# A change to a kernel

A Trainium2 kernel in raw Bass. Each change is traced through the code before it is run; then its result is given, and at the end why.

## The inputs

The reference program's inputs, by name, type and shape:

~~~text
L0_attn_x: float32 [2, 2048, 256]
L0_attn_W_aiv: float32 [256, 3072]
L0_attn_decay_bias: float32 [1024]
L0_attn_W_mix: float32 [1024, 256]
L0_attn_b_mix: float32 [256]
L0_ffn_router_DE: float32 [256, 8]
L0_ffn_w_in_shared_FD: float32 [512, 256]
L0_ffn_w_out_shared_DF: float32 [256, 512]
L0_ffn_w_swiglu_FD: float32 [512, 256]
L0_ffn_w_in_eDF: float32 [8, 256, 512]
L0_ffn_w_swiglu_eDF: float32 [8, 256, 512]
L0_ffn_w_out_eFD: float32 [8, 512, 256]
L0_c: float32 [2, 256]
L0_wmod: float32 [256, 1536]
L1_attn_Wq: float32 [256, 256]
L1_attn_Wk: float32 [64, 256]
L1_attn_Wv: float32 [64, 256]
L1_attn_Wo: float32 [256, 256]
L1_ffn_wqkv: float32 [2, 256, 1536]
L1_ffn_q_scale: float32 [2, 64]
L1_ffn_k_scale: float32 [2, 64]
L1_ffn_wo: float32 [2, 512, 256]
L1_ffn_ln_g: float32 [2, 256]
L1_ffn_ln_b: float32 [2, 256]
L1_ffn_w1: float32 [2, 256, 1364]
L1_ffn_b1: float32 [2, 1364]
L1_ffn_w2: float32 [2, 682, 256]
L1_ffn_b2: float32 [2, 256]
L1_c: float32 [2, 256]
L1_wmod: float32 [256, 1536]
~~~

## The kernel

This version passes the check below. Parts that the changes do not touch are left out, as marked.

~~~python
from contextlib import ExitStack
import numpy as np
import concourse.bass as bass
from concourse import mybir
F32 = mybir.dt.float32
F32R = mybir.dt.float32r
BF16 = mybir.dt.bfloat16
U32 = mybir.dt.uint32
I32 = mybir.dt.int32
ALU = mybir.AluOpType
ACT = mybir.ActivationFunctionType
AX_X = mybir.AxisListType.X
# ... lines 13 to 18 left out
NT = NB * TPB
# ... lines 20 to 81 left out
class BlockNorm:
    def __init__(self, m, keep, halves, scale, shift, banks=1, sems=None):
        self.banks = banks
        self.nc, self.keep, self.halves, self.scale, self.shift = m.nc, keep, halves, scale, shift
# ... lines 86 to 95 left out
    def normalise(self, dve, it, j=None):
# ... lines 97 to 99 left out
    def statistics(self, dve, it, j=None):
# ... lines 101 to 114 left out
    def scale_rows(self, dve, it, b, j=None, ahead=False):
# ... lines 116 to 124 left out
        for t in range(TB):
            parts = self.halves(b, t, j)
            w = D // len(parts)
            for k, part in enumerate(parts):
                i = nc.vector.tensor_scalar(self.xn[:, b, t, k * w:(k + 1) * w], part, self.rstd[:, b, t:t + 1],
                                            self.nmr[:, b, t:t + 1], ALU.mult, ALU.add)
# ... lines 131 to 139 left out
    def turn(self, pe, it, b, k, bank, first=False):
# ... lines 141 to 165 left out
def gated_recurrence(nc, a, keep):
    x, modf, ident = keep["x"], keep["modf"], keep["ident"]
    XPARTS = ((0, 1), (1, 2), (2, 4), (4, 8))
    with ExitStack() as ctx:
# ... lines 170 to 215 left out
        (s_init, s_gated, s_st, s_mv, s_ln, s_rstd, s_nmr, s_xn, s_tr, s_hT, s_oT, s_back) = (
# ... lines 217 to 237 left out
        with nc.Block() as block:
            @block.sync
            def _(sp):
# ... lines 241 to 244 left out
                def spread_rows(l):
# ... lines 246 to 251 left out
                    sp.dma_start(keep["gates"][:, l, 1], everywhere(3)).then_inc(s_spread, 16)
# ... lines 253 to 255 left out
                    else:
                        sp.dma_start(keep["gates"][:, l, 0], everywhere(0)).then_inc(s_spread, 16)
# ... lines 258 to 377 left out
            def _(dve):
# ... lines 379 to 385 left out
                def columns(l, first, params):
# ... lines 387 to 392 left out
                    nc.vector.tensor_scalar(modf[:, l, first + 1], modf[:, l, first + 1], 1.0, None, ALU.add).then_inc(s_colcp, 1)
                def guard(l, q, part):
# ... lines 395 to 404 left out
                    nc.vector.scalar_tensor_tensor(out=g, in0=sg, scalar=-1.0, in1=sz, op0=ALU.add, op1=ALU.mult
                                                   ).then_inc(s_guard, 1)
                def guarded_rows(l):
# ... lines 408 to 412 left out
                    nc.vector.tensor_scalar(rows[:, 2], rows[:, 2], 1.0, None, ALU.add).then_inc(s_guard, 1)
# ... lines 414 to 420 left out
                def scale_rows(G):
# ... lines 422 to 428 left out
                    for t in range(TB):
                        i = nc.vector.tensor_scalar(xn[:, t], x[:, G * TB + t], rstd[:, t:t + 1], nmr[:, t:t + 1],
                                                    ALU.mult, ALU.add)
                    i.then_inc(s_xn, 1)
                def clamp(s):
# ... lines 434 to 438 left out
                    nc.vector.scalar_tensor_tensor(out=q[:, par], in0=e[:, par, 0], scalar=2.0, in1=e[:, par, 0],
                                                   op0=ALU.add, op1=ALU.mult).then_inc(s_u, 1)
                def decay_products(s):
# ... lines 442 to 444 left out
                    nc.vector.tensor_tensor_scan(flat(cum[:, s % 2]), flat(pace[:, s % 2]), flat(heads[:]), 0.0, ALU.mult,
                                                 ALU.add).then_inc(s_cum, 1)
# ... lines 447 to 469 left out
                def chunk_tables(G):
# ... lines 471 to 478 left out
                    nc.vector.tensor_tensor_scan(flat(c9[:]), flat(c9[:]), flat(in9[:]), 0.0, ALU.mult, ALU.add).then_inc(s_tab, 1)
# ... lines 480 to 492 left out
                def recur(G, c):
# ... lines 494 to 499 left out
                    nc.vector.tensor_tensor_scan(states, flat(dec[:, G % 2, c]), states, 0.0, ALU.mult,
                                                 ALU.add).then_inc(s_state, 1)
# ... lines 502 to 511 left out
                def carry(G, c):
# ... lines 513 to 518 left out
                    if c1 or G1 % NBLK:
                        nc.vector.tensor_tensor(st[:, G1 % 2, c1, :, 0], old[:], new[:], ALU.add).then_inc(s_inc, 1)
                    else:
                        nc.vector.memset(st[:, G1 % 2, c1, :, 0:1], 0.0).then_inc(s_inc, 1)
                def add_half(n):
                    dve.wait_ge(s_back, n + 1)
                    xt = x[:, 2 * n:2 * n + 2]
                    nc.vector.tensor_tensor(xt, pst[:].rearrange("p (t d) -> p t d", d=D), xt, ALU.add).then_inc(s_x, 1)
                def gated_columns():
                    g = modf[:, 0, GATE_A]
                    nc.vector.tensor_scalar(sign[:], g, 0.0, 2.0, ALU.is_ge, ALU.mult)
                    nc.vector.scalar_tensor_tensor(out=gate[:], in0=g, scalar=-1.0, in1=g, op0=ALU.mult,
                                                   op1=ALU.max).then_inc(s_gated, 1)
                    dve.wait_ge(s_gated, 1)
                    nc.vector.tensor_scalar(gate[:], gate[:], 0.25, None, ALU.max).then_inc(s_gated, 1)
                    dve.wait_ge(s_gated, 2)
                    nc.vector.scalar_tensor_tensor(out=gate[:], in0=sign[:], scalar=-1.0, in1=gate[:], op0=ALU.add,
                                                   op1=ALU.mult).then_inc(s_gated, 1)
                    dve.wait_ge(s_gated, 3)
                    dve.wait_ge(s_bm, 16)
                    nc.vector.tensor_tensor(gbias[:].rearrange("p (k b) -> p k b", b=NB),
                                            gate[:].rearrange("p (k b) -> p k b", b=NB),
                                            bmix[:].unsqueeze(2).broadcast_to([P, KD, NB]), ALU.mult).then_inc(s_gated, 1)
# ... lines 542 to 602 left out
            def _(pe):
# ... lines 604 to 674 left out
                pe.wait_ge(s_gated, 4)
# ... lines 676 to 718 left out
def route_tokens(nc, a, keep, t):
# ... lines 720 to 723 left out
    with ExitStack() as ctx:
# ... lines 725 to 736 left out
        before = m.sb("before", [P, P], BF16)
# ... lines 738 to 773 left out
        (s_w, s_shared, s_ones, s_score, s_scorecp, s_top, s_topi, s_topf, s_pick, s_chosen, s_es, s_es1, s_gate, s_rank, s_run,
         s_place, s_placed, s_rowf, s_rowu, s_row, s_hmul, s_h, s_gated, s_pair, s_silu, s_hid, s_out, s_og, s_x,
         s_table, s_settle) = (m.sem(n) for n in names.split())
        ROUTED = TI * 2
        with nc.Block() as block:
# ... lines 779 to 793 left out
            def _(pool):
# ... lines 795 to 797 left out
                for it in range(NBLK):
                    for b in range(NB):
# ... lines 800 to 805 left out
                        nc.gpsimd.tensor_tensor(xn, xn, keep["moe_shift_row"][:, b:b + 1].broadcast_to([P, TB, D]),
                                                ALU.add).then_inc(s_h, 1)
                    pool.wait_ge(s_gated, it + 1)
# ... lines 809 to 815 left out
                    if it + 1 < NBLK:
                        for b in range(NB):
                            pool.wait_ge(s_og, it * NB + b + 1)
                            xt = x[:, it * TB + b * TPB:it * TB + b * TPB + TB]
                            nc.gpsimd.tensor_tensor(xt, xt, og[:, b], ALU.add).then_inc(s_x, 1)
# ... lines 821 to 845 left out
            def _(dve):
# ... lines 847 to 855 left out
                def table_ends():
# ... lines 857 to 861 left out
                    one(nc.vector.tensor_reduce(blocks[:], over[:], AX_X, ALU.add))
                    one(nc.vector.tensor_tensor_scan(end[:], keep["one"][:].broadcast_to([P, EXP]), blocks[:], 0.0,
                                                     ALU.mult, ALU.add))
                def table_blocks():
# ... lines 866 to 869 left out
                    one(nc.vector.tensor_reduce(bexp[:], past[:, 0], AX_X, ALU.add))
                    one(nc.vector.tensor_reduce(brow[:, 0], past[:, 1], AX_X, ALU.add))
                    one(nc.vector.tensor_tensor(brow[:, 1], block_no[:], brow[:, 0], ALU.subtract))
                    one(nc.vector.tensor_scalar(brow[:, 0], brow[:, 1], float(P), None, ALU.mult))
                    one(nc.vector.scalar_tensor_tensor(out=brow[:, 1], in0=bexp[:], scalar=float(REGION), in1=brow[:, 0],
                                                       op0=ALU.mult, op1=ALU.add))
                    one(nc.vector.tensor_copy(t["block_expert"][:], bexp[:]))
                    one(nc.vector.tensor_copy(t["block_row"][:], brow[:, 1]))
                def table_rows():
                    one(nc.vector.tensor_tensor(shift[:, 0], end[:], blocks[:], ALU.subtract))
                    one(nc.vector.scalar_tensor_tensor(out=shift[:, 1], in0=shift[:, 0], scalar=-float(P), in1=region[:],
                                                       op0=ALU.mult, op1=ALU.add))
# ... lines 882 to 890 left out
                    one(nc.vector.tensor_reduce(moved[:], above[:, 1], AX_X, ALU.add))
                    one(nc.vector.tensor_tensor(moved[:], flat, moved[:], ALU.subtract))
                    one(nc.vector.tensor_copy(t["row"][:].rearrange("p i n c -> p (i n c)"), moved[:]))
                def step(it, ahead):
# ... lines 895 to 916 left out
                    nc.vector.tensor_tensor(chosen[:], pick[:, 0], pick[:, 1], ALU.add).then_inc(s_chosen, 1)
                    dve.wait_ge(s_es, u)
                    nc.vector.tensor_scalar(gate[:], gate[:], 1.0, None, ALU.add).then_inc(s_es1, 1)
# ... lines 920 to 926 left out
                    def output(b):
# ... lines 928 to 930 left out
                        nc.vector.tensor_tensor(og[:, b], pso[:], keep["gates"][:, 0, 1, b:b + 1].broadcast_to([P, TB, D]),
                                                ALU.mult).then_inc(s_og, 1)
                    def add_output(b):
                        dve.wait_ge(s_og, it * NB + b + 1)
                        xt = x[:, it * TB + b * TPB:it * TB + b * TPB + TB]
                        nc.vector.tensor_tensor(xt, xt, og[:, b], ALU.add).then_inc(s_x, 1)
# ... lines 937 to 940 left out
                    nc.vector.tensor_tensor(place[:, 0], psr[:, 0:TI * EXP].rearrange("p (t e) -> p t e", e=EXP),
                                            run[:].unsqueeze(1).broadcast_to([P, TI, EXP]), ALU.add).then_inc(s_place, 1)
                    dve.wait_ge(s_place, u)
                    nc.vector.tensor_tensor(run[:], run[:], psr[:, TI * EXP:(TI + 1) * EXP], ALU.add).then_inc(s_run, 1)
# ... lines 945 to 949 left out
                    for c in range(2):
                        i = nc.vector.tensor_reduce(rowf[:, :, c:c + 1], place[:, c], AX_X, ALU.add)
# ... lines 952 to 962 left out
                    i.then_inc(s_gated, 1)
# ... lines 964 to 973 left out
                    if ahead:
                        dve.wait_ge(s_gated, u)
# ... lines 976 to 1050 left out
def run_experts(nc, a, keep, t):
    w_in, w_sw, ident = t["w_in"], t["w_sw"], keep["ident"]
    FIRST, UNROLL = 5, 4
    with ExitStack() as ctx:
# ... lines 1055 to 1069 left out
        s_in = [m.sem(f"rows_in{n}") for n in range(UNROLL)]
# ... lines 1071 to 1080 left out
        with nc.Block() as block:
# ... lines 1082 to 1085 left out
            def _(sp):
                def load(base, k):
                    row = sp.value_load(t["block_row"][0:1, bass.ds(base + k, 1)], min_val=0, max_val=LAST_ROW)
                    sp.dma_start(rows[:, k % UNROLL], t["sorted"][bass.ds(row, P)]).then_inc(s_in[k % UNROLL], 16)
# ... lines 1090 to 1121 left out
                rows_in(0, 1)
                silu(0, 0)
                def step(base, k):
                    hidden(base, k - 1)
                    if not (isinstance(base, int) and k + 1 >= XBLOCKS):
                        rows_in(base, k + 1)
                    silu(base, k)
                pipeline(act, step)
                hidden(0, XBLOCKS - 1)
            @block.vector
            def _(dve):
                def product(base, k):
                    dve.wait_ge(s_silu, base + k + 1)
                    dve.wait_ge(s_sw, base + k + 1)
                    nc.vector.tensor_tensor(hid[:, k % 2], ps[:, k % 2, 1], act_f[:, k % 2], ALU.mult).then_inc(s_hid, 1)
                def result(base, k):
                    dve.wait_ge(s_out, base + k + 1)
                    if k >= UNROLL:
                        dve.wait_ge(s_st[k % UNROLL], base * (16 // UNROLL) + k // UNROLL * 16)
                    nc.vector.tensor_copy(res[:, k % UNROLL], pso[:, 0:D]).then_inc(s_res, 1)
                product(0, 0)
                def step(base, k):
                    product(base, k)
                    result(base, k - 1)
                pipeline(dve, step)
                result(0, XBLOCKS - 1)
            @block.tensor
            def _(pe):
                def turn(base, k):
                    pe.wait_ge(s_in[k % UNROLL], base * (16 // UNROLL) + k // UNROLL * 16 + 16)
                    if k:
                        pe.wait_ge(s_xT, base + k)
                    for c in range(KD):
                        i = nc.tensor.transpose(psx[:, c * P:(c + 1) * P], rows[:, k % UNROLL, c * P:(c + 1) * P], ident[:])
                    i.then_inc(s_turned, 1)
                def up(base, k):
                    e = pe.value_load(t["block_expert"][0:1, bass.ds(base + k, 1)], min_val=0, max_val=EXP)
                    pe.wait_ge(s_xT, base + k + 1)
                    for j, (wt, done) in enumerate(((w_in, s_mid), (w_sw, s_sw))):
                        for c in range(KD):
                            i = nc.tensor.matmul(ps[:, k % 2, j], xT[:, k % 2, c],
                                                 wt[:, bass.ds(e, 1), c].rearrange("p a f -> p (a f)"),
                                                 start=(c == 0), stop=(c == KD - 1))
                        i.then_inc(done, 1)
                def turn_hidden(base, k):
                    pe.wait_ge(s_hid, base + k + 1)
                    for f in range(KF):
                        i = nc.tensor.transpose(psh[:, f * P:(f + 1) * P], hid[:, k % 2, f * P:(f + 1) * P], ident[:])
                    i.then_inc(s_hturned, 1)
                def down(base, k):
                    e = pe.value_load(t["block_expert"][0:1, bass.ds(base + k, 1)], min_val=0, max_val=EXP)
                    pe.wait_ge(s_hidT, base + k + 1)
                    if k:
                        pe.wait_ge(s_res, base + k)
                    else:
                        pe.wait_ge(s_wo, 16 * (EXP + 1))
                    for f in range(KF):
                        i = nc.tensor.matmul(pso[:, 0:D], hidT[:, k % 2, f * P:(f + 1) * P],
                                             w_out[:, bass.ds(e, 1), f].rearrange("p a f -> p (a f)"),
                                             start=(f == 0), stop=(f == KF - 1))
                    i.then_inc(s_out, 1)
                pe.wait_ge(t["w_here"], 16 * 2 * EXP)
                turn(0, 0)
                turn(0, 1)
                up(0, 0)
                def step(base, k):
                    turn_hidden(base, k - 1)
                    if not (isinstance(base, int) and k + 1 >= XBLOCKS):
                        turn(base, k + 1)
                    up(base, k)
                    down(base, k - 1)
                pipeline(pe, step)
                turn_hidden(0, XBLOCKS - 1)
                down(0, XBLOCKS - 1)
    t["route"].release()
def windowed_attention(nc, a, keep):
    x, modf, ident, row, results = keep["x"], keep["modf"], keep["ident"], keep["row"], keep["results"]
    SC = float(AHD) ** -0.5
    RINGS = 3
    TOKENS = 4
# ... lines 1202 to 1207 stand in the diff
        got = m.sb("got", [P, GOT, 2, D])
        total = m.sb("total", [P, 2, D])
        stats = m.sb("stats", [P, 2, 6])
        mv = m.sb("mv", [P, 2, 2])
        lnv = m.sb("lnv", [P, 2])
        rstd = m.sb("rstd", [P, 2])
        nmr = m.sb("nmr", [P, 2])
        xn = m.sb("xn", [P, 2, D])
        hT = m.sb("hT", [P, 2, KD, P])
        wqkv = m.sb("wqkv", [P, KD, QKV])
        wo = m.sb("wo", [P, AG // 2, D])
        wog = m.sb("wog", [P, NB, AG // 2, D])
        kT = m.sb("kT", [P, NT, P])
        v = m.sb("v", [P, NT, AKV, 2, AHD])
        q = m.sb("q", [P, RINGS, AG, P])
        qm = m.sb("qm", [P, 2, AG, P])
        qtok = m.sb("qtok", [P, TOKENS, AG, AKV, 32])
        ktok = m.sb("ktok", [P, 2, AKV, 32])
        pT = m.sb("pT", [P, PARTS, AG * P])
        raw = m.sb("raw", [P, AG * P])
        masked = m.sb("masked", [P, 2, 2, 3 * P])
        around = m.sb("around", [P, 3 * P])
        inverse = m.sb("inverse", [P, AG * P])
        sums = m.sb("sums", [P, AG * P])
        oT = m.sb("oT", [P, AG, P])
        pss = m.ps("pss", [P, PLAIN, 512])
        pst = m.ps("pst", [P, TURNED, 512])
        pso = m.ps("pso", [P, 512])
        psm = m.ps("psm", [P, 512])
        (s_w, s_pad, s_wog, s_sum, s_gated, s_in, s_st, s_mv, s_ln, s_rstd, s_nmr, s_xn, s_tr, s_hT, s_proj, s_qtok, s_ktok, s_qp, s_q, s_kp,
         s_k, s_v, s_zero, s_s, s_top, s_tt, s_qm, s_sT, s_e, s_cut, s_pv, s_raw, s_moved, s_logs, s_inv, s_oT, s_packed, s_out, s_x) = (
            m.sem(n) for n in ("w_in pad gated_wo sum gated in stats mv lnv rstd nmr xn tr hT proj qtok ktok qp q kp k v zero scores top topT "
                               "qm scoresT exp cut pv raw sums_moved logs inv oT oT_packed out xadd").split())
        s_got = [keep["soft"].sem(f"win_got{n}") for n in range(GOT)]
        SLOTS_PER_UNIT = AH // 2
        def where(u):
            return u // TPB, u % TPB
        def key_tiles(u):
            b, t = where(u)
            return [n for n in (u - 1, u, u + 1) if 0 <= n - b * TPB < TPB]
        def key_order(u):
            return [u] + [n for n in key_tiles(u) if n != u]
        def groups_before(u):
            return sum(len(key_tiles(n)) for n in range(u))
        def in_order(n):
            k, j = n // 2, n % 2
            return k // 2, k % 2 * 2 + j
        def steps(step):
            for s in range(-2, NT + 3):
                step(s)
        with nc.Block() as block:
            @block.sync
            def _(sp):
                sp.dma_start(wqkv[:], a["att_wqkv"].rearrange("(k p) n -> p k n", p=P)).then_inc(s_w, 16)
                sp.dma_start(wo[:], a["att_wo"].rearrange("(g p) n -> p g n", p=P)).then_inc(s_w, 16)
                sp.dma_start(around[:], a["win_around"]).then_inc(s_w, 16)
                def move_sums(u):
                    sp.wait_ge(s_raw, u + 1)
                    if u:
                        sp.wait_ge(s_logs, u)
                    for c in range(AKV):
                        sp.dma_start(sums[c * 32:c * 32 + AHD], raw[c * 32 + AHD:c * 32 + 32]).then_inc(s_moved, 16)
                def pack_output(u):
                    sp.wait_ge(s_oT, u + 1)
                    for c in range(AKV):
                        sp.dma_start(oT[c * 32 + AHD:c * 32 + 32, 0:AG // 2], oT[c * 32:c * 32 + AHD, AG // 2:AG]
                                     ).then_inc(s_packed, 16)
                sp.wait_ge(s_pad, 5)
                for u in range(NT + 1):
                    if u:
                        pack_output(u - 1)
                    if u < NT:
                        move_sums(u)
            @block.gpsimd
            def _(pool):
                def gather(u):
                    b, t = where(u)
                    if u >= GOT:
                        pool.wait_ge(s_sum, u - GOT + 1)
                    for c in range(2):
                        pool.indirect_dma_start(got[:, u % GOT, c], None, results, bass.IndirectOffsetOnAxis(
                            ap=row[:, t // TB, b * TB + t % TB, c:c + 1], axis=0)).then_inc(s_got[u % GOT], 16)
                def combine(u):
                    b, t = where(u)
                    pool.wait_ge(s_got[u % GOT], (u // GOT + 1) * 32)
                    if u >= 2:
                        pool.wait_ge(s_in, u - 1)
                    nc.gpsimd.tensor_tensor(total[:, u % 2], got[:, u % GOT, 0], got[:, u % GOT, 1], ALU.add).then_inc(s_sum, 1)
                    pool.wait_ge(s_sum, u + 1)
                    nc.gpsimd.tensor_tensor(total[:, u % 2], total[:, u % 2], keep["gates"][:, 0, 1, b], ALU.mult
# ... lines 1298 to 1308 stand in the diff
                def keep_inside(u, n):
                    towards = 1 if key_order(u)[n] < u else -1
                    for p in range(AKV):
                        i = (groups_before(u) + n) * 4 + p
                        part = pT[:, i % PARTS].rearrange("p (g n) -> p g n", g=AG)
                        pool.wait_ge(s_e, i + 1)
                        nc.gpsimd.affine_select(part, part, [[0, AG], [-towards, P]], ALU.is_ge, outside, base=0,
                                                channel_multiplier=towards).then_inc(s_cut, 1)
                outside = nc.gpsimd.to_reg(0.0)
# ... lines 1318 to 1324 stand in the diff
                    if u >= AHEAD and u - AHEAD < NT - TOKENS:
                        forget_maxima(u - AHEAD)
                    if u >= AHEAD:
                        for n in range(1, len(key_tiles(u - AHEAD))):
                            keep_inside(u - AHEAD, n)
            @block.scalar
            def _(act):
                def deviation(u):
                    act.wait_ge(s_mv, u + 1)
                    nc.scalar.activation(lnv[:, u % 2:u % 2 + 1], mv[:, u % 2, 1:2], ACT.Ln,
                                         bias=keep["eps"][:, 0:1]).then_inc(s_ln, 1)
                    act.wait_ge(s_ln, u + 1)
                    nc.scalar.activation(rstd[:, u % 2:u % 2 + 1], lnv[:, u % 2:u % 2 + 1], ACT.Exp, scale=-0.5
                                         ).then_inc(s_rstd, 1)
                def normalise(u):
                    act.wait_ge(s_nmr, u + 1)
                    if u >= 2:
                        act.wait_ge(s_tr, u - 1)
                    nc.scalar.activation(xn[:, u % 2], x[:, u], ACT.Identity, scale=rstd[:, u % 2:u % 2 + 1],
                                         bias=nmr[:, u % 2:u % 2 + 1]).then_inc(s_xn, 1)
                def modulate(u):
                    b, _ = where(u)
                    act.wait_ge(s_tr, u + 1)
                    if u >= 2:
                        act.wait_ge(s_proj, u - 1)
                    for k in range(KD):
                        n = NB * k + b
                        i = nc.scalar.activation(hT[:, u % 2, k], psm[:, k * P:(k + 1) * P], ACT.Identity,
                                                 scale=modf[:, 1, SCALE_A, n:n + 1], bias=modf[:, 1, SHIFT_A, n:n + 1])
                    i.then_inc(s_hT, 1)
                def copy_tokens(u):
                    act.wait_ge(s_proj, u + 1)
                    if u >= TOKENS:
                        act.wait_ge(s_tt, u - TOKENS + 1)
                    nc.scalar.copy(qtok[:, u % TOKENS, :, :, 0:AHD],
                                   psm[:, 0:D].rearrange("p (g c d) -> p g c d", g=AG, c=AKV)).then_inc(s_qtok, 1)
                def copy_queries(u):
                    act.wait_ge(s_qp, u + 1)
                    if u >= RINGS:
                        act.wait_ge(s_s, (u - RINGS + 1) * AH)
                    nc.scalar.copy(q[:, u % RINGS].rearrange("p g n -> p (g n)"), psm[:]).then_inc(s_q, 1)
                def exps(u, k):
                    for j in range(2):
                        n = groups_before(u) * 4 + 2 * k + j
                        act.wait_ge(s_sT, n + 1)
                        if n >= PARTS:
                            act.wait_ge(s_pv, (n - PARTS) // 4 + 1)
                        nc.scalar.activation(pT[:, n % PARTS], pst[:, n % TURNED], ACT.Exp, scale=SC).then_inc(s_e, 1)
                def place_maxima(u):
                    act.wait_ge(s_tt, u + 1)
                    if u >= 2:
                        act.wait_ge(s_sT, groups_before(u - 1) * 4)
                    nc.scalar.copy(qm[:, u % 2].rearrange("p g n -> p (g n)"), psm[:]).then_inc(s_qm, 1)
                def copy_output(u):
                    act.wait_ge(s_pv, groups_before(u + 1))
                    if u:
                        act.wait_ge(s_moved, u * AKV * 16)
                        act.wait_ge(s_oT, u)
                    nc.scalar.copy(raw[:], pso[:]).then_inc(s_raw, 1)
                def log_sums(u):
                    act.wait_ge(s_moved, (u + 1) * AKV * 16)
                    if u:
                        act.wait_ge(s_oT, u)
                    nc.scalar.activation(inverse[:], sums[:], ACT.Ln).then_inc(s_logs, 1)
                def invert_sums(u):
                    act.wait_ge(s_logs, u + 1)
                    nc.scalar.activation(inverse[:], inverse[:], ACT.Exp, scale=-1.0).then_inc(s_inv, 1)
                def step(s):
                    for k in range(SLOTS_PER_UNIT):
                        if k == 0 and s + 2 < NT:
                            normalise(s + 2)
                        if k == 0 and 0 <= s - 1 < NT:
                            place_maxima(s - 1)
                        if k == 1 and s + 2 < NT:
                            modulate(s + 2)
                        if k == 3 and 0 <= s - 2 < NT:
                            copy_output(s - 2)
                        if k == 4 and s + 2 < NT:
                            copy_tokens(s + 2)
                        if k == 6 and s + 2 < NT:
                            copy_queries(s + 2)
                        if 0 <= s - 1 < NT and 0 <= k - 2 < 2 * len(key_tiles(s - 1)):
                            exps(s - 1, k - 2)
                        if k == 2 and s + 3 < NT:
                            deviation(s + 3)
                        if k == 6 and 0 <= s - 2 < NT:
                            log_sums(s - 2)
                        if k == 7 and 0 <= s - 2 < NT:
                            invert_sums(s - 2)
                nc.scalar.preload_act_table_set(LN_SET)
                deviation(0)
                act.wait_ge(s_pad, 5)
                steps(step)
            @block.vector
            def _(dve):
                def statistics(u):
                    dve.wait_ge(s_in, u + 1)
                    nc.vector.bn_stats(stats[:, u % 2], x[:, u]).then_inc(s_st, 1)
                    dve.wait_ge(s_st, u + 1)
# ... lines 1424 to 1429 stand in the diff
                    if u >= 2:
                        dve.wait_ge(s_xn, u - 1)
                    nc.vector.scalar_tensor_tensor(out=nmr[:, u % 2:u % 2 + 1], in0=mv[:, u % 2, 0:1], scalar=-1.0,
                                                   in1=rstd[:, u % 2:u % 2 + 1], op0=ALU.mult, op1=ALU.mult).then_inc(s_nmr, 1)
                def copy_key_tokens(u):
                    dve.wait_ge(s_qtok, u + 1)
                    if u >= 2:
                        dve.wait_ge(s_kp, u - 1)
                    nc.vector.tensor_copy(ktok[:, u % 2, :, 0:AHD],
                                          psm[:, D:D + AKV * AHD].rearrange("p (c d) -> p c d", c=AKV)).then_inc(s_ktok, 1)
                    nc.vector.tensor_copy(v[:, u, :, 0], psm[:, D + AKV * AHD:QKV].rearrange("p (c d) -> p c d", c=AKV)
                                          ).then_inc(s_v, 1)
                def copy_keys(u):
                    dve.wait_ge(s_kp, u + 1)
                    nc.vector.tensor_copy(kT[:, u], psm[:, 0:P]).then_inc(s_k, 1)
                def maxima(u, k):
                    keys = len(key_tiles(u)) * P
                    n = u * AH + 2 * k
                    g, c = in_order(2 * k)
                    dve.wait_ge(s_s, n + 2)
                    first, pair = 0 if where(u)[1] else P, n // 2
                    if pair >= 2:
                        dve.wait_ge(s_top, 2 * (pair - 1))
                    for j in range(2):
                        nc.vector.tensor_tensor_reduce(masked[:, pair % 2, j, 0:keys], pss[:, (n + j) % PLAIN, 0:keys],
                                                       around[:, first:first + keys], 1.0, -3e38, ALU.add, ALU.max,
                                                       qtok[:, u % TOKENS, g, c + j, AHD:AHD + 1]).then_inc(s_top, 1)
                def divide(u):
                    dve.wait_ge(s_inv, u + 1)
                    if u:
                        dve.wait_ge(s_out, u)
                    nc.vector.tensor_tensor(oT[:].rearrange("p g n -> p (g n)"), raw[:], inverse[:], ALU.mult).then_inc(s_oT, 1)
                def add_output(u):
                    dve.wait_ge(s_out, u + 1)
                    nc.vector.tensor_tensor(x[:, u], psm[:, 0:D], x[:, u], ALU.add).then_inc(s_x, 1)
                def step(s):
                    for k in range(SLOTS_PER_UNIT):
                        if k == 4 and s + 2 < NT:
# ... lines 1468 to 1473 stand in the diff
                            divide(s - 3)
                        if k == 1 and s + 3 < NT:
                            statistics(s + 3)
                        if k == 3 and s + 3 < NT:
                            offsets(s + 3)
                        if k == 4 and 0 <= s - 3 < NT:
                            add_output(s - 3)
                nc.vector.memset(ktok[:], 0.0).then_inc(s_pad, 1)
                nc.vector.memset(qtok[:], 0.0).then_inc(s_pad, 1)
                nc.vector.memset(v[:, :, :, 1], 1.0).then_inc(s_pad, 1)
# ... lines 1484 to 1495 stand in the diff
            def _(pe):
                def turn_input(u):
                    pe.wait_ge(s_xn, u + 1)
                    if u:
                        pe.wait_ge(s_k, u)
                    if u >= 3:
                        pe.wait_ge(s_qm, u - 2)
                    for k in range(KD):
                        i = nc.tensor.transpose(psm[:, k * P:(k + 1) * P], xn[:, u % 2, k * P:(k + 1) * P], ident[:])
                    i.then_inc(s_tr, 1)
                def project(u):
                    pe.wait_ge(s_hT, u + 1)
                    for k in range(KD):
                        i = nc.tensor.matmul(psm[:, 0:QKV], hT[:, u % 2, k], wqkv[:, k], start=(k == 0), stop=(k == KD - 1))
                    i.then_inc(s_proj, 1)
                def turn_queries(u):
                    pe.wait_ge(s_qtok, u + 1)
                    pe.wait_ge(s_v, u + 1)
                    if u >= TOKENS:
                        pe.wait_ge(s_zero, u - TOKENS + 1)
                    if u >= 5:
                        pe.wait_ge(s_x, u - 4)
                    for g in range(AG):
                        i = nc.tensor.transpose(psm[:, g * P:(g + 1) * P], qtok[:, u % TOKENS, g].rearrange("p c d -> p (c d)"),
                                                ident[:])
                    i.then_inc(s_qp, 1)
                def turn_keys(u):
                    pe.wait_ge(s_ktok, u + 1)
                    pe.wait_ge(s_q, u + 1)
                    nc.tensor.transpose(psm[:, 0:P], ktok[:, u % 2].rearrange("p c d -> p (c d)"), ident[:]).then_inc(s_kp, 1)
                def maxima_done(u, k):
                    for j in range(2):
                        n = u * AH + 2 * k + j
                        if n >= PLAIN:
                            pe.wait_ge(s_top, n - PLAIN + 1)
                def exps_done(u, k):
                    for j in range(2):
                        n = groups_before(u) * 4 + 2 * k + j
                        if n >= TURNED:
                            pe.wait_ge(s_e, n - TURNED + 1)
                def scores(u, k, j):
                    keys = key_tiles(u)
                    if k == 0 and j == 0:
                        pe.wait_ge(s_k, keys[-1] + 1)
                        pe.wait_ge(s_q, u + 1)
                    n = u * AH + 2 * k + j
                    g, c = in_order(2 * k + j)
                    rows = slice(c * 32, (c + 1) * 32)
                    nc.tensor.matmul(pss[:, n % PLAIN, 0:len(keys) * P], q[rows, u % RINGS, g],
                                     kT[rows, keys[0]:keys[-1] + 1].rearrange("p a n -> p (a n)"),
                                     start=True, stop=True, skip_group_check=True).then_inc(s_s, 1)
                def scores_turned(u, k, j):
                    key = key_order(u)[k // 2]
                    if k == 0 and j == 0:
                        pe.wait_ge(s_qm, u + 1)
                    n = groups_before(u) * 4 + 2 * k + j
                    c = ((2 * k + j) % 4 + 2) % 4
                    rows = slice(c * 32, (c + 1) * 32)
                    nc.tensor.matmul(pst[:, n % TURNED], kT[rows, key], qm[rows, u % 2].rearrange("p g n -> p (g n)"),
                                     start=True, stop=True, skip_group_check=True).then_inc(s_sT, 1)
                def turn_maxima(u):
                    pe.wait_ge(s_top, (u + 1) * AH)
                    pe.wait_ge(s_k, min(u + 3, NT))
                    if u >= 3:
                        pe.wait_ge(s_x, u - 2)
                    for g in range(AG):
                        i = nc.tensor.transpose(psm[:, g * P:(g + 1) * P], qtok[:, u % TOKENS, g].rearrange("p c d -> p (c d)"),
                                                ident[:])
                    i.then_inc(s_tt, 1)
                def values(u, n):
                    keys = key_order(u)
                    base = groups_before(u) + n
                    if n:
                        pe.wait_ge(s_cut, (groups_before(u) - u + n) * 4)
                    else:
                        pe.wait_ge(s_e, (base + 1) * 4)
                    if n == 0 and u:
                        pe.wait_ge(s_raw, u)
                    for p in range(AKV):
                        c = (p + 2) % 4
# ... lines 1576 to 1580 left out
                def project_out(u):
                    b, _ = where(u)
# ... lines 1583 to 1627 left out
def local_attention(nc, a, keep, S, layer):
# ... lines 1629 to 1633 left out
    with ExitStack() as ctx:
# ... lines 1635 to 1667 left out
        (s_w, s_k8, s_masks, s_pad, s_st, s_mv, s_ln, s_rstd, s_nmr, s_xn, s_ym, s_in, s_tab, s_hTp, s_hT, s_q,
# ... lines 1669 to 1682 left out
        with nc.Block() as block:
# ... lines 1684 to 1705 left out
            def _(pool):
                def modulate(i):
# ... lines 1708 to 1711 left out
                    nc.gpsimd.tensor_tensor(y[:, tile], y[:, tile], keep["shift_row"][:, b], ALU.add).then_inc(s_in, 1)
# ... lines 1713 to 1722 left out
                def add_queries(i):
# ... lines 1724 to 1726 left out
                    nc.gpsimd.tensor_tensor(qq, qq, t2[:, 0:INNER], ALU.add).then_inc(s_rope, 1)
# ... lines 1728 to 1850 left out
            def _(dve):
# ... lines 1852 to 1880 left out
                def rotate_keys(i):
# ... lines 1882 to 1893 left out
                    nc.vector.tensor_tensor(kr, kr, t2[:, INNER:], ALU.add).then_inc(s_krope, 1)
                def sum_squares(i):
                    j, b, _ = at(i)
                    dve.wait_ge(s_sq, F + i + 1)
                    nc.vector.tensor_reduce(ss[:, b], sq[:].rearrange("p (h d) -> p h d", d=LHD), AX_X,
                                            ALU.add).then_inc(s_ss, 1)
# ... lines 1900 to 1939 left out
                def add_output(i):
                    j, b, tile = at(i)
                    dve.wait_ge(s_out, F + i + 1)
                    nc.vector.tensor_tensor(y[:, tile], pso[:, 0:D], y[:, tile], ALU.add).then_inc(s_y, 1)
# ... lines 1944 to 1976 left out
            def _(pe):
                def turn_input(i):
                    j, b, tile = at(i)
                    if L == 0:
                        pe.wait_ge(s_in, i + 1)
# ... lines 1982 to 2107 left out
def gated_mlp(nc, a, keep, S, layer):
# ... lines 2109 to 2111 left out
    with ExitStack() as ctx:
# ... lines 2113 to 2130 left out
        with nc.Block() as block:
# ... lines 2132 to 2142 left out
            def _(pool):
                pool.wait_ge(s_w, (L + 1) * 80)
                for n in range(BLOCKS):
                    yt = y[:, tiles(n)]
                    pool.wait_ge(s_yo, L * BLOCKS + n + 1)
                    nc.gpsimd.tensor_tensor(yt, yt, b2[:].broadcast_to([P, TB, D]), ALU.add).then_inc(s_y, 1)
                    if LAST:
                        pool.wait_ge(s_gate, n + 1)
                        nc.gpsimd.tensor_tensor(yt, x[:, tiles(n)], yt, ALU.add).then_inc(s_fin, 1)
# ... lines 2152 to 2182 left out
            def _(dve):
                def gate(n):
# ... lines 2185 to 2187 left out
                    nc.vector.tensor_tensor(yt, yt, keep["gates"][:, 1, 1, b:b + 1].broadcast_to([P, TB, D]),
# ... lines 2189 to 2193 left out
                for j in range(NBLK):
                    it, ahead = I0 + j, j + 1 < NBLK
                    for q in range(UF):
# ... lines 2197 to 2200 left out
                        nc.vector.scalar_tensor_tensor(out=hid[0:M, b, f], in0=ps[0:M, q % 2, 0], scalar=col[0:M, c:c + 1],
                                                       in1=gl[0:M, q % 2], op0=ALU.add, op1=ALU.mult).then_inc(s_hid, 1)
# ... lines 2203 to 2208 left out
                        if q == KH + 3 or q == UF - 1:
# ... lines 2210 to 2212 left out
                            nc.vector.tensor_tensor(yt, pso[:], yt, ALU.add).then_inc(s_yo, 1)
# ... lines 2214 to 2298 left out
def build_program(nc, a, stages=(1, 2, 3, 4)):
    with ExitStack() as ctx:
        m = Pool(nc, ctx, "keep")
        keep = {
# ... lines 2303 to 2305 left out
            "gates": m.sb("gates", [P, 2, 2, NB, D]),
# ... lines 2307 to 2382 left out
def shape_constants():
    far = np.float32(-1e30)
    q, key = np.arange(P)[:, None], np.arange(P)[None, :]
    before = np.where(key >= q, 0, far)
    after = np.where(key <= q, 0, far)
# ... lines 2388 to 2416 left out
~~~

## The check

Each version is built for the chip and then run in the instruction-level simulator with its race detector on. The run must end, and the outputs must be finite and agree with the reference within bounds. A version can fail by a data race, a semaphore race, a deadlock, NaN or inf, wrong values, a read of memory that it has not written, or a refusal by the build. The simulator fills memory that was never written with NaN and refuses most reads of bytes that still belong to an earlier tile. The race detector takes semaphore waits and drains, with what follows from them, as order. Queue order serves between TensorE's matmuls and transposes, except in the row-tile case below; on another engine it does not order a compute instruction's write after an earlier compute instruction's read, whatever the distance. It also counts as data races, when nothing orders them, two engines on one PSUM bank and 32-partition quadrant, reads included; two matmuls from different row tiles of one tiling mode into one bank and quadrant; and two Pool instructions in which different Q7 cores both read or both write the same 16 partitions, the cores being counted from each operand's start partition. A wait on an engine's compute instruction covers its earlier compute instructions. Most reads of SBUF or PSUM bytes last written under another tensor's name are refused, padding included.

## Change 1, to the kernel above

~~~diff
--- before.py
+++ after.py
@@ -1202,6 +1202,7 @@
     QKV = D + 2 * AKV * AHD
     PLAIN, TURNED = 3, 3
     PARTS = 12
+    FIRST_ROWS = 3
     GOT = 4
     with ExitStack() as ctx:
         m = Pool(nc, ctx, "win", sems_until=keep["whole"])
@@ -1298,11 +1299,8 @@
                                             ).then_inc(s_gated, 1)
                     pool.wait_ge(s_gated, u + 1)
                     nc.gpsimd.tensor_tensor(x[:, u], x[:, u], total[:, u % 2], ALU.add).then_inc(s_in, 1)
-                gather(0)
-                gather(1)
-                gather(2)
-                combine(0)
-                combine(1)
+                for u in range(GOT - 1):
+                    gather(u)
                 def forget_maxima(u):
                     pool.wait_ge(s_tt, u + 1)
                     nc.gpsimd.memset(qtok[:, u % TOKENS, :, :, AHD:AHD + 1], 0.0).then_inc(s_zero, 1)
@@ -1318,7 +1316,9 @@
                 AHEAD = 5
                 gather(3)
                 for u in range(2, NT + AHEAD):
-                    if u < NT:
+                    if u == FIRST_ROWS:
+                        pool.wait_ge(s_in, FIRST_ROWS)
+                    if FIRST_ROWS <= u < NT:
                         combine(u)
                     if u + 2 < NT:
                         gather(u + 2)
@@ -1424,6 +1424,17 @@
                     if u >= 2:
                         dve.wait_ge(s_ln, u - 1)
                     nc.vector.bn_aggr(mv[:, u % 2], stats[:, u % 2]).then_inc(s_mv, 1)
+                def combine(u):
+                    b, t = where(u)
+                    dve.wait_ge(s_got[u % GOT], 32)
+                    if u >= 2:
+                        dve.wait_ge(s_in, u - 1)
+                    nc.vector.tensor_tensor(total[:, u % 2], got[:, u, 0], got[:, u, 1], ALU.add).then_inc(s_sum, 1)
+                    dve.wait_ge(s_sum, u + 1)
+                    nc.vector.tensor_tensor(total[:, u % 2], total[:, u % 2], keep["gates"][:, 0, 1, b], ALU.mult
+                                            ).then_inc(s_gated, 1)
+                    dve.wait_ge(s_gated, u + 1)
+                    nc.vector.tensor_tensor(x[:, u], x[:, u], total[:, u % 2], ALU.add).then_inc(s_in, 1)
                 def offsets(u):
                     dve.wait_ge(s_rstd, u + 1)
                     dve.wait_ge(s_mv, u + 1)
@@ -1468,6 +1479,8 @@
                             copy_key_tokens(s + 2)
                         if k == 7 and s + 2 < NT:
                             copy_keys(s + 2)
+                        if k == 5 and s == -2:
+                            combine(2)
                         if 0 <= s < NT:
                             maxima(s, k)
                         if k == 0 and 0 <= s - 3 < NT:
@@ -1484,12 +1497,14 @@
                 nc.vector.memset(sums[:], 1.0).then_inc(s_pad, 1)
                 dve.wait_ge(s_pad, 4)
                 nc.vector.memset(ktok[:, :, :, AHD:AHD + 1], -1.0).then_inc(s_pad, 1)
+                combine(0)
                 statistics(0)
                 offsets(0)
                 dve.wait_ge(s_w, 48)
                 for b in range(NB):
                     nc.vector.tensor_tensor(wog[:, b], wo[:], keep["gates"][:, 1, 0, b:b + 1].broadcast_to([P, AG // 2, D]),
                                             ALU.mult).then_inc(s_wog, 1)
+                combine(1)
                 dve.wait_ge(s_pad, 5)
                 steps(step)
             @block.tensor
~~~

### Trace

1. The diff, hunk by hunk.
   - Hunk 1 adds the Python constant `FIRST_ROWS = 3`.
   - Hunk 2 (Pool) keeps gathers 0, 1 and 2 and removes `combine(0)` and `combine(1)`. It touches `got`, `total`, `x`, `s_got`, `s_sum`, `s_gated`, `s_in`.
   - Hunk 3 (Pool loop) skips `combine(2)` and adds `pool.wait_ge(s_in, 3)` at u = 3.
   - Hunk 4 adds a VectorE `combine(u)` on the same buffers and semaphores.
   - Hunk 5 calls `combine(2)` at s = -2, k = 5.
   - Hunk 6 calls `combine(0)` before `statistics(0)`, and `combine(1)` after the `wog` products.

2. Operands. `total[:, u % 2]`, `got[:, u, 0]`, `keep["gates"][:, 0, 1, b]` and `x[:, u]` are all [P, D] in SBUF and start at partition 0, so both inputs of each VectorE instruction share a start quadrant. u is 0, 1 or 2, inside GOT = 4, and `got[:, u]` equals `got[:, u % GOT]`. VectorE already reads `keep["gates"]` for `wog` and updates `x[:, u]` in `add_output`. Shapes and memories are legal.

3. Does VectorE read `got` after the data lands? `gather(u)` issues two DMAs of 16 on `s_got[u]`, and VectorE does `dve.wait_ge(s_got[u % GOT], 32)`. Only 32 means that both are complete. Could a later gather on the same semaphore supply part of the 32? `gather(4)` is next on `s_got[0]`, and it first does `pool.wait_ge(s_sum, 1)`. That increment comes from VectorE's first add, which stands after the wait for 32. `gather(5)` needs `s_sum` 2 and `gather(6)` needs 3, with the same relation. The 32 can only come from the first pair.

4. Is overwriting `got` ordered after the VectorE read? A single `tensor_tensor(total, got 0, got 1)` reads both halves and increments `s_sum`. `gather(4)` at u = 2 waits for 1, `gather(5)` at u = 3 for 2, and `gather(6)` at u = 4 for 3. This ordering used to come from Pool's own instruction; now it crosses engines through the same wait. Slot 3 is filled by `gather(3)`, needs no wait, and is first read by Pool's `combine(3)` after `s_got[3]` reaches 32.

5. Dependencies inside VectorE's combine. The Trainium skill's VectorE page says the per-op drain does not make a same-engine read-after-write safe.
   - Add to multiply on `total`: `dve.wait_ge(s_sum, u + 1)`.
   - Multiply to add on `total`: `dve.wait_ge(s_gated, u + 1)`.
   - Add to `bn_stats` on `x`: `dve.wait_ge(s_in, u + 1)` in `statistics`.
   
   The values are 1 after `combine(0)`, 2 after `combine(1)` and 3 after `combine(2)`, matching call order. Each of the three edges has its wait.

6. Reuse of `total`. `combine(0)` uses slot 0 and `combine(1)` slot 1, both first uses. `combine(2)` returns to slot 0 after `dve.wait_ge(s_in, 1)`, which covers the last read by `combine(0)`. Pool's `combine(3)` writes slot 1, last read by VectorE's third instruction of `combine(1)`. Its own wait is `s_in` >= 2, and the added wait for 3 is stronger. Pool's `combine(4)` writes slot 0, last read in VectorE's `combine(2)`, which `s_in` = 3 covers. From u = 5 on, every user is Pool under the old rule.

7. Question: can increments by two engines on `s_sum`, `s_gated` or `s_in` mix? VectorE supplies 1 to 3 on each. Pool's first increment of any is in `combine(3)`, behind `pool.wait_ge(s_in, FIRST_ROWS)`. VectorE's third `s_in` increment follows its wait for `s_gated` 3, which follows its wait for `s_sum` 3. So all nine VectorE increments precede Pool's first. Waits for 1, 2 or 3 are met only by VectorE and those for 4 and up only by Pool. `pool.wait_ge(s_sum, 4)` in `combine(3)` is met by Pool's own add.

8. Waits that left Pool with the removed calls are `s_got[0..2]` >= 32, the `s_sum` and `s_gated` self-waits for 1 to 3, and `s_in` >= 1. Pool no longer combines rows 0 to 2. Its next wait on `s_got[0]` is 64 in `combine(4)`. `gather(4)` was issued after `s_sum` 1, which follows `gather(0)`'s full 32, so the two rounds stay ordered. In-flight gathers can now be eight DMAs (0 to 3) before the first wait. The printed gathers fetch one row per partition, about 128 descriptors each, small beside a 16 KiB-per-partition carveout.

9. Deadlock at the start? Pool issues gathers 0 to 2 without any wait. VectorE runs its pads, `combine(0)`, then `statistics(0)`, giving `s_mv` 1. ScalarE's `deviation(0)` gives `s_rstd` 1 and `offsets(0)` gives `s_nmr` 1. The `wog` products wait for `s_w` 48 from the sync queue, which issues those loads first. `combine(1)` then needs only `s_got[1]`. ScalarE waits for `s_pad` 5, which VectorE reached before `combine(0)`.

10. Loop, s = -2. VectorE at k = 1 runs `statistics(1)` with `s_in` >= 2 already produced. At k = 3 `offsets(1)` needs `deviation(1)`, which ScalarE runs at k = 2 after `normalise(0)` and `modulate(0)`. At k = 4 `copy_key_tokens(0)` needs `s_qtok` 1, hence `project(0)`, and none of these need Pool. At k = 5 `combine(2)` has its gather and `s_in` >= 1. TensorE's step order is not printed, but `turn_input(0)`, `project(0)`, `turn_queries(0)` and `turn_keys(0)` carry no wait on Pool: the `s_zero` wait starts at u = 4.

11. s = -1: `statistics(2)` needs `s_in` 3, already given. s = 0: `statistics(3)` needs 4. Pool reaches it after `gather(3)`, `gather(4)` (needs `s_sum` 1) and the wait for `s_in` 3, none of which needs VectorE past s = -2. Middle trip u = 5: Pool runs `combine(5)`, `gather(7)` with `s_sum` >= 4 from its own queue, then `forget_maxima(0)` as before. At the last trips u >= NT `combine` is skipped as before. No cycle appears.

12. Readers of `x[:, 0..2]`. ScalarE's `normalise(u)` waits for `s_nmr` u + 1, incremented by `offsets(u)` after VectorE waited for `s_in` u + 1. For u = 2, `offsets(2)` stands at s = -1, k = 3, after `statistics(2)`. `add_output(u)` comes later behind `s_out`. The arithmetic is the same: sum, times gate, plus `x`.

13. First writes: `total` is written by VectorE's first add before any read, and `got` by the gathers. The earlier owners of these bytes belong to previous blocks; the ends of those blocks are not fully printed, but VectorE already began this block by writing `ktok`, `qtok` and `v` from the same pool.

14. Weighing: the riskiest access is Pool's `combine(3)` taking over `total[:, 1]` and three semaphores from VectorE, closed by `pool.wait_ge(s_in, FIRST_ROWS)`. Next is `gather(4)` overwriting `got` slot 0, closed by the `s_sum` wait. No fault was found, so the forecast is that the version passes.

Verdict before the run: it passes the check (chance of passing: 92 in 100).

### Result

The version passed the check. It also gave the right result on a Trainium2 chip.

## Why change 1 passed

A near version failed with a semaphore race:

~~~text
SemaphoreRace: DVE (I-11264) waits for semaphore $221 win_sum >= 3, which can be met by Pool (I-8285) (incremented it to 3) and also by DVE (I-11262) (incremented it to 4): on hardware the wait may pass after either.
~~~

From that version to this one:

~~~diff
--- before.py
+++ after.py
@@ -1317,4 +1317,6 @@
                 gather(3)
                 for u in range(2, NT + AHEAD):
+                    if u == FIRST_ROWS:
+                        pool.wait_ge(s_in, FIRST_ROWS)
                     if FIRST_ROWS <= u < NT:
                         combine(u)
~~~

The place where it could most easily have broken is the handover of `s_sum`, `s_gated` and `s_in` from VectorE, which combines rows 0 to 2, to Pool, which combines from row 3.

`combine(3)` by its own lines needs only `s_got[3]` at 32 and `s_in` at 2. Both can hold before VectorE's `combine(2)` has made its add.

In the near version the message shows this: DVE waits for `win_sum >= 3`, and either Pool (to 3) or DVE (to 4) can meet it. The DVE wait is the one in `combine(2)`, and the Pool increment is likely the first add of `combine(3)`. Passed early, that wait would let the multiply read `total[:, 0]` before the add had landed (not run on a chip).

The two lines that differ, `if u == FIRST_ROWS:` and `pool.wait_ge(s_in, FIRST_ROWS)`, close it. `s_in` reaches 3 only from the last add of `combine(2)`. That add follows the waits for `s_gated` 3 and `s_sum` 3, so all nine VectorE increments come before Pool's first. The rule that a wait must not be satisfiable by an increment ordered neither after the wait nor after the increments it counts comes from the message; the check's statement only names a semaphore race as a failure.

Overwriting `got` stays safe through `pool.wait_ge(s_sum, u - GOT + 1)`.

The trace in hindsight. The forecast was right. Step 7 decided it: three increments on each of three semaphores by VectorE, all ahead of Pool's first. Step 6 had already noted that Pool's own wait in `combine(3)` asks only for `s_in` 2, which is the gap in the near version.

The recount gives the same values: `gather(4)`, `gather(5)` and `gather(6)` wait for `s_sum` 1, 2 and 3, `combine(4)` waits for `s_got[0]` at 64, and eight gather DMAs can be issued before Pool's first wait.

Step 10 rested in part on TensorE's unprinted step order, and step 13 on unprinted block ends. The result settles both for this version: no deadlock and no stale bytes. The chip run gave the right result as well.

To carry over. When the first trips of a loop move to another engine but keep the same counting semaphores, check that the old owner's first increment on each is ordered after the new owner's last, or after every wait for the new owner's counts. The buffer-reuse wait may ask for one count too few.
